# A change to a kernel

A Trainium2 kernel in Tile. Each change is traced through the code before it is run; then its result is given, and at the end why.

## The inputs

From the reference program:

~~~python
kernel_name = 'mk_gps_d2_gnn_r8_40cd40'
~~~

The reference program's inputs, by name, type and shape:

~~~text
x: float32 [1250, 512]
src: int32 [40000]
dst: int32 [40000]
edge_attr_8: float32 [40000, 8]
L0_gnn_Wq: float32 [512, 512]
L0_gnn_bq: float32 [512]
L0_gnn_Wk: float32 [512, 512]
L0_gnn_bk: float32 [512]
L0_gnn_Wv: float32 [512, 512]
L0_gnn_bv: float32 [512]
L0_gnn_Wo: float32 [512, 512]
L0_gnn_bo: float32 [512]
L0_gnn_ln_att_g: float32 [512]
L0_gnn_ln_att_b: float32 [512]
L0_gnn_ln_ff_g: float32 [512]
L0_gnn_ln_ff_b: float32 [512]
L0_gnn_W1: float32 [1024, 512]
L0_gnn_b1: float32 [1024]
L0_gnn_W2: float32 [512, 1024]
L0_gnn_b2: float32 [512]
L0_mix_Wq: float32 [512, 8, 64]
L0_mix_bq: float32 [8, 64]
L0_mix_Wk: float32 [512, 8, 64]
L0_mix_bk: float32 [8, 64]
L0_mix_Wv: float32 [512, 8, 64]
L0_mix_bv: float32 [8, 64]
L0_mix_Wo: float32 [8, 64, 512]
L0_mix_bo: float32 [512]
L0_mix_ln1_scale: float32 [512]
L0_mix_ln1_bias: float32 [512]
L0_mix_W1: float32 [512, 256]
L0_mix_b1: float32 [256]
L0_mix_W2: float32 [256, 512]
L0_mix_b2: float32 [512]
L0_mix_ln2_scale: float32 [512]
L0_mix_ln2_bias: float32 [512]
L0_ffn_ln_g: float32 [512]
L0_ffn_ln_b: float32 [512]
L0_ffn_Wq: float32 [512, 512]
L0_ffn_Wk: float32 [512, 512]
L0_ffn_Wv: float32 [512, 512]
L0_ffn_Wo: float32 [512, 512]
L0_ffn_qn_g: float32 [64]
L0_ffn_kn_g: float32 [64]
L0_ffn_gate_W: float32 [512, 8]
L0_ffn_gate_b: float32 [8]
L0_ffn_W1: float32 [8, 512, 256]
L0_ffn_b1: float32 [8, 256]
L0_ffn_W2: float32 [8, 256, 512]
L0_ffn_b2: float32 [8, 512]
L1_gnn_W_gcn: float32 [512, 512]
L1_gnn_b_gcn: float32 [512]
L1_gnn_W_dense: float32 [512, 512]
L1_gnn_b_dense: float32 [512]
L1_mix_w_qkv: float32 [1536, 512]
L1_mix_w_proj: float32 [512, 512]
L1_mix_b_proj: float32 [512]
L1_mix_w_q: float32 [8, 64]
L1_mix_w_k: float32 [8, 64]
L1_ffn_w_q: float32 [512, 512]
L1_ffn_keys: float32 [8, 256, 2, 32]
L1_ffn_weight_down_embed: float32 [8192, 512]
L1_ffn_weight_up_embed: float32 [8192, 512]
~~~

## The kernel

This version passes the check below. Parts that the changes do not touch are left out, as marked.

~~~python
import math
from contextlib import ExitStack
import numpy as np
import concourse.bass as bass
import concourse.tile as tile
from concourse import mybir
from concourse.masks import make_identity
from concourse._compat import with_exitstack
F32 = mybir.dt.float32
BF16 = mybir.dt.bfloat16
I32 = mybir.dt.int32
U32 = mybir.dt.uint32
AF = mybir.ActivationFunctionType
OP = mybir.AluOpType
AX = mybir.AxisListType
PSUM = bass.MemoryType.PSUM
DRAM = bass.MemoryType.DRAM
SYNC = mybir.DependencyInfo(mybir.DependencyClass.Sync, mybir.DependencyReason.DATA)
P = 128
N = 1250
NP = 1280
NT = NP // P
TAIL = N - (NT - 1) * P
C = 512
KC = C // P
H = 8
D = C // H
E = 40000
EF = E // P
EC = EF + 1
EREM = E - EF * P
B = 3
G = 2 * B
W3 = 3 * (H + 1)
CH = H + 1
NKEY = NP * NP
NB = -(-EC // B)
NROW = NKEY + (G + 1) * P
BIG = 1.0e30
LOWEST = -3.0e38
WSHIFT = 40.0
CHUNKS = ((0, 512), (512, 512), (1024, 256))
GROUPS = ((0, 4), (4, 4), (8, 2))
NEXP = 8
TOPK = 16
NKEYS = 256
# ... lines 47 to 51 left out
):
    COLS[_name] = (sum(n for _, n in COLS.values()), _n)
NCOL = sum(n for _, n in COLS.values())
# ... lines 55 to 58 left out
def tile_gps_layers(ctx: ExitStack, tc: tile.TileContext, a, out):
    nc = tc.nc
    const = ctx.enter_context(tc.tile_pool(name="const", bufs=1))
    s_psum = ctx.enter_context(ExitStack())
    psum = s_psum.enter_context(tc.tile_pool(name="psum", bufs=1, space=PSUM))
    dram = ctx.enter_context(tc.tile_pool(name="dram", bufs=1, space=DRAM))
    def ps_mm(shape=(P, 512), name="mm"):
        return psum.tile(list(shape), F32, tag="mm", bufs=3, name=name)
    def ps_pairs(name):
        return psum.tile([P, B, W3], F32, tag=name, bufs=2 if name == "even" else 1, name=name)
    def ps_tr(shape=(P, 512), name="tr"):
        return psum.tile(list(shape), F32, tag="tr", bufs=2, name=name)
    ident = const.tile([P, P], F32, name="ident")
    make_identity(nc, ident)
# ... lines 73 to 75 left out
    nc.gpsimd.iota(diff, pattern=[[1, P]], base=0, channel_multiplier=-1,
                   allow_small_or_imprecise_dtypes=True)
    tri_t = const.tile([P, P], F32, name="tri_t")
    nc.vector.tensor_scalar(tri_t, diff, 0.0, None, op0=OP.is_ge)
    identb = const.tile([P, P], BF16, name="identb")
    nc.vector.tensor_copy(identb, ident)
    onesb = const.tile([P, P], BF16, name="onesb")
    nc.vector.memset(onesb, 1.0)
    cspread = const.tile([P, 2, P], F32, name="cspread")
    nc.vector.memset(cspread, 0.0)
    for i in range(2):
        for e in range(2):
            r = 64 * i + 32 * e
            nc.vector.memset(cspread[r:r + 1, i, e * D:(e + 1) * D], 1.0)
    cmask = const.tile([P, P], F32, name="cmask")
    nc.vector.tensor_scalar(cmask, diff, 0.0, -BIG, op0=OP.is_gt, op1=OP.mult)
# ... lines 92 to 101 left out
    def load_w(pool, name, kc, n, tag="w", bufs=None, eng=nc.sync):
        t = pool.tile([P, kc, n], F32, tag=tag, name=name, bufs=bufs)
        eng.dma_start(t, a[name].rearrange("(c p) o -> p c o", p=P))
        return t
    def rsqrt(pool, v, shape, eps, name, tag="rs"):
        w = pool.tile(shape, F32, tag=tag + "w", name=name + "w")
        nc.vector.tensor_scalar_add(w, v, eps)
        s = pool.tile(shape, F32, tag=tag + "s", name=name + "s")
        nc.scalar.activation(s, w, AF.Sqrt)
        r = pool.tile(shape, F32, tag=tag + "r", name=name + "r")
        nc.vector.reciprocal(r, s)
        nc.vector.tensor_mul(s, r, r)
        nc.vector.tensor_mul(s, s, w)
        nc.vector.tensor_scalar(s, s, -0.5, 1.5, op0=OP.mult, op1=OP.add)
        nc.vector.tensor_mul(r, r, s)
        return r
    def norm_stats(pool, x_t, eps, name):
        st = pool.tile([P, 6], F32, tag="ln_st", name=name + "st")
        nc.vector.bn_stats(st, x_t)
        mv = pool.tile([P, 2], F32, tag="ln_mv", name=name + "mv")
        nc.vector.bn_aggr(mv, st)
        return mv[:, 0:1], rsqrt(pool, mv[:, 1:2], [P, 1], eps, name)
    def norm(pool, dst, x_t, eps, name):
        m, r = norm_stats(pool, x_t, eps, name)
        nc.vector.tensor_scalar(dst, x_t, m, r, op0=OP.subtract, op1=OP.mult)
    def norm_affine(pool, dst, x_t, eps, g, b, name):
        m, r = norm_stats(pool, x_t, eps, name)
        nc.vector.scalar_tensor_tensor(dst, x_t, m, g, op0=OP.subtract, op1=OP.mult)
        nc.vector.scalar_tensor_tensor(dst, dst, r, b, op0=OP.mult, op1=OP.add)
    def transposed(dst, tiles, t, gain=None, shift=None):
        ps = ps_tr((P, KC, P))
        for c in range(KC):
            nc.tensor.transpose(ps[:, c, :], tiles[:, c * P:(c + 1) * P], ident)
        to = dst[:, :, t * P:(t + 1) * P]
        if gain is None:
            nc.any.tensor_copy(to, ps)
        else:
            for c in range(KC):
                nc.vector.tensor_scalar(to[:, c, :], ps[:, c, :], col(gain, c), col(shift, c),
                                        op0=OP.mult, op1=OP.add)
    def mm(ps, pairs):
        for i, (l, r) in enumerate(pairs):
            nc.tensor.matmul(ps, lhsT=l, rhs=r, start=i == 0, stop=i == len(pairs) - 1)
    def node_mm(ps, xT, t, w, n0=0, n1=C):
        mm(ps, [(xT[:, c, t * P:(t + 1) * P], w[:, c, n0:n1]) for c in range(xT.shape[1])])
    def chan_mm(ps, w, m, xT, c0, cn):
        mm(ps, [(w[:, c, m * P:(m + 1) * P], xT[:, c, c0:c0 + cn]) for c in range(xT.shape[1])])
    adj = dram.tile([NROW, CH], F32, name="adj")
    key_d = dram.tile([EC, P], F32, name="key_d")
    cnt_d = dram.tile([NP, NP], F32, name="cnt_d")
# ... lines 152 to 158 stand in the diff
    s_edge = ctx.enter_context(ExitStack())
    pe = s_edge.enter_context(tc.tile_pool(name="edge", bufs=1, side="right"))
    s_tmp = ctx.enter_context(ExitStack())
    ptmp = s_tmp.enter_context(tc.tile_pool(name="edgetmp", bufs=1, side="right"))
    zrow = pe.tile([P, 1800], F32, name="zrow")
    nc.gpsimd.memset(zrow, 0.0)
    adj_p = adj[0:NKEY, :].rearrange("(p r) c -> p (r c)", p=P)
    step = 16 * 1800
    for z0 in range(0, NKEY * CH // P, step):
        nc.sync.dma_start(adj_p[:, z0:z0 + step].rearrange("p (a f) -> p a f", f=1800),
                            zrow[:, None, :].to_broadcast([P, 16, 1800]))
    nc.sync.dma_start(adj[NKEY:NROW, :].rearrange("(p r) c -> p (r c)", p=P), zrow[:, :(G + 1) * CH])
    def edge_column(name, src, width, dt, fill):
        t = ptmp.tile([P, EC, width] if width > 1 else [P, EC], dt, name=name)
        nc.vector.memset(t[:, EF], fill) if width > 1 else nc.vector.memset(t[:, EF:EC], fill)
        nc.scalar.dma_start(t[:, :EF], src[0:EF * P].rearrange(
            "(p j) k -> p j k" if width > 1 else "(p j) -> p j", j=EF))
        tail = src[EF * P:E]
        nc.scalar.dma_start(t[:EREM, EF] if width > 1 else t[:EREM, EF:EC],
                          tail if width > 1 else tail[:, None])
        return t
    src_i = edge_column("src_i", a["src"], 1, I32, 0)
    dst_i = edge_column("dst_i", a["dst"], 1, I32, 0)
    wgt = edge_column("wgt", a["edge_attr_8"], H, F32, -BIG)
    spare_i = pe.tile([P, G + 1], I32, name="spare_i")
    nc.gpsimd.iota(spare_i, pattern=[[P, G + 1]], base=NKEY, channel_multiplier=1)
# ... lines 185 to 196 stand in the diff
                            spare[:, None, :G].to_broadcast([P, EC // G, G]), op=OP.subtract)
    if whole < EC:
        nc.vector.tensor_tensor(keyrel[:, whole:], key[:, whole:], spare[:, :EC - whole], op=OP.subtract)
    for c0 in range(0, EC, P):
        cn = min(P, EC - c0)
        ps = ps_tr((P, P))
        nc.tensor.transpose(ps[:cn, :], key[:, c0:c0 + cn], ident)
        kt = ptmp.tile([P, P], F32, tag="kt", name="kt", bufs=2)
        nc.vector.tensor_copy(kt[:cn], ps[:cn, :])
        nc.scalar.dma_start(key_d[c0:c0 + cn, :], kt[:cn])
    mx = pe.tile([P, H], F32, name="mx")
    nc.vector.tensor_reduce(mx, wgt.rearrange("p j h -> p h j"), axis=AX.X, op=OP.max)
    ps = ps_tr((P, P))
    nc.tensor.transpose(ps[:H, :], mx, ident)
    mxt = pe.tile([H, 1], F32, name="mxt")
    nc.vector.tensor_reduce(mxt, ps[:H, :], axis=AX.X, op=OP.max)
    ps = ps_tr((P, P))
    nc.tensor.matmul(ps[:, :H], lhsT=mxt[:, 0:1].to_broadcast([H, P]), rhs=ident[:H, :H],
                     start=True, stop=True)
    nc.vector.tensor_scalar(mx, ps[:, :H], -1.0, WSHIFT, op0=OP.mult, op1=OP.add)
    nc.vector.tensor_tensor(wgt, wgt, mx[:, None, :].to_broadcast([P, EC, H]), op=OP.add)
    nc.scalar.activation(wgt, wgt, AF.Exp)
    w3 = pe.tile([P, EC, W3], BF16, name="w3")
    nc.gpsimd.memset(w3, 0.0)
    nc.gpsimd.memset(w3[:, :, H:H + 1], 1.0)
    for i in range(3):
        part = w3[:, :, i * CH:i * CH + H]
        nc.vector.tensor_copy(part, wgt)
        if i < 2:
            nc.vector.tensor_tensor(wgt, wgt, part, op=OP.subtract)
    upto = pe.tile([P, B, P], BF16, name="upto")
    nc.vector.memset(upto, 1.0)
    nc.vector.tensor_scalar(upto[:, B - 1, :], diff, 0.0, None, op0=OP.is_le)
    s_tmp.close()
    pew = s_edge.enter_context(tc.tile_pool(name="edgew", bufs=2, side="right"))
    scattered = []
    def scatter_edges():
        def load_keys(c0):
            cn = min(G + B, EC - c0)
            kr = pew.tile([P, (G + B) * P], F32, name="kr")
            queue = nc.scalar if c0 == 0 else nc.sync
# ... lines 238 to 240 left out
        def add_pairs(acc, eq, n, weights, start):
            for k in range(n):
                nc.tensor.matmul(acc[:, k, :], lhsT=eq[:, k * P:(k + 1) * P], rhs=weights,
                                 start=start and k == 0, stop=True, skip_group_check=True)
        def own(acc, kr, k0, c0, g, cnt, fresh):
            for c in range(g):
                n = (c + 1) * P
                eq = pew.tile([P, B * P], BF16, name="eq", bufs=3)
                nc.vector.scalar_tensor_tensor(
                    eq[:, :n], kr[:, k0 * P:k0 * P + n], key[:, c0 + c:c0 + c + 1],
                    upto[:, B - 1 - c:, :].rearrange("p c x -> p (c x)"), op0=OP.is_equal, op1=OP.mult,
                    accum_out=cnt[:, c:c + 1])
                add_pairs(acc, eq, c + 1, w3[:, c0 + c, :], fresh and c == 0)
        def across(acc, kr, k0, n, c0, g, weights, cnt, fresh):
            for c in range(g):
                eq = pew.tile([P, B * P], BF16, name="eqx", bufs=3)
                nc.vector.tensor_scalar(eq[:, :n * P], kr[:, k0 * P:(k0 + n) * P],
                                        key[:, c0 + c:c0 + c + 1], None, op0=OP.is_equal, op1=OP.add,
                                        accum_out=cnt[:, c:c + 1])
                add_pairs(acc, eq, n, weights(c), fresh and c == 0)
        def scatter(acc, cnt, c0, g, place):
            tot = pew.tile([P, B, CH], F32, name="tot", bufs=NB)
            nc.vector.tensor_reduce(tot[:, :g], acc[:, :g].rearrange("p c (t n) -> p c n t", t=3),
                                    axis=AX.X, op=OP.add)
            row = pew.tile([P, B], F32, name="row")
            nc.vector.scalar_tensor_tensor(row[:, :g], cnt[:, :g], 1.0, keyrel[:, c0:c0 + g],
                                           op0=OP.is_equal, op1=OP.mult)
            idx = pew.tile([P, B], I32, name="idx", bufs=NB)
            nc.vector.tensor_tensor(idx[:, :g], row[:, :g], spare[:, place:place + g], op=OP.add)
            near, cur = (scattered[-1] if scattered else []), []
            for c in range(g):
                st = nc.gpsimd.indirect_dma_start(
                    out=adj, out_offset=bass.IndirectOffsetOnAxis(ap=idx[:, c:c + 1], axis=0),
                    in_=tot[:, c, :], in_offset=None, compute_op=OP.add)
                for x in cur + near:
                    tc.declare_no_dep(st.ins, x.ins, reason="rows of a batch and of the one next to it differ")
                for x in (scattered[-2] if len(scattered) > 1 else []):
                    tc.add_manual_dep(st.ins, x.ins.name, SYNC, reason="rows of batches may agree")
                cur.append(st)
            scattered.append(cur)
        even = None
        for c0 in range(0, EC, G):
            g = min(B, EC - c0)
            o0 = c0 + g
            og = min(B, EC - o0)
            n0 = o0 + og
            ng = min(B, EC - n0)
            kr = load_keys(c0)
            acc = even or ps_pairs("even")
            cnt = pew.tile([P, B], F32, name="cnte")
            own(acc, kr, 0, c0, g, cnt, even is None)
# ... lines 292 to 294 left out
            scatter(acc, cnt, c0, g, 0)
            even = None
            if og:
                odd = ps_pairs("odd")
                own(odd, kr, g, o0, og, cnts[:, 1], True)
                if ng:
                    wx = pew.tile([P, B, W3], BF16, name="wx")
                    nc.vector.scalar_tensor_tensor(
                        wx[:, :og], cnts[:, 0, :og, None].to_broadcast([P, og, W3]), 0.0,
                        w3[:, o0:o0 + og, :], op0=OP.is_equal, op1=OP.mult)
                    even = ps_pairs("even")
                    across(even, kr, g + og, ng, o0, og, lambda c: wx[:, c, :], cnts[:, 2], True)
                cnt = pew.tile([P, B], F32, name="cnto")
                nc.vector.tensor_reduce(cnt[:, :og], cnts[:, :3 if ng else 2, :og].rearrange("p k c -> p c k"),
                                        axis=AX.X, op=OP.add)
                scatter(odd, cnt, o0, og, B)
            yield
    edges = scatter_edges()
    def pump(n):
        for _ in range(n):
            next(edges, None)
    with tc.tile_pool(name="mix", bufs=1) as pm, tc.tile_pool(name="mixw", bufs=2) as pw:
# ... lines 317 to 323 left out
        def row(name):
# ... lines 325 to 344 left out
        va = pm.tile([P, NT, H, D + 1], F32, tag="c", name="va")
        nc.gpsimd.memset(va[:, :, :, D:D + 1], 1.0)
        for t in range(NT):
            ps = ps_mm()
            node_mm(ps, xnT, t, wk)
            nc.vector.tensor_tensor(kp[:, t, :], ps, bke, op=OP.add)
            nc.vector.tensor_scalar_max(kp[:, t, :], kp[:, t, :], eps)
            ps = ps_mm()
            node_mm(ps, xnT, t, wv)
            nc.vector.tensor_tensor(va[:, t, :, :D], ps.rearrange("p (h d) -> p h d", h=H),
                                    row("mix_bv").rearrange("p (h d) -> p h d", h=H), op=OP.add)
            pump(1)
        kv = pm.tile([P, KC, 2, D + 1], F32, name="kv")
        nc.gpsimd.memset(kv, 0.0)
        for j in range(KC):
            ps = ps_mm((P, 2, D + 1), name="kvps")
            for t in range(NT):
                n = TAIL if t == NT - 1 else P
                nc.tensor.matmul(ps, lhsT=kp[:n, t, j * P:(j + 1) * P], rhs=va[:n, t, 2 * j:2 * j + 2, :],
                                 start=t == 0, stop=t == NT - 1)
            nc.any.tensor_copy(kv[:D, j, 0, :], ps[:D, 0, :])
            nc.any.tensor_copy(kv[D:, j, 1, :], ps[D:, 1, :])
            pump(1)
        wq = load_w(pm, "L0_mix_Wq", KC, C, bufs=2)
        qpT = pm.tile([P, KC, NP], F32, tag="c", name="qpT")
        for c0, cn in CHUNKS:
            for m in range(KC):
                ps = ps_mm()
# ... lines 373 to 376 left out
        wo = load_w(pm, "L0_mix_Wo", KC, C, bufs=2)
        w1 = load_w(pm, "L0_mix_W1", KC, 256, bufs=2)
        b2b = rows_bc(pm, a["gnn_rows"][2:3], 1, name="gnn_b2")[:, 0, :]
        nc.vector.tensor_tensor(b2b, row("ln2_b"), b2b, op=OP.add)
        h = pm.tile([P, NT, C], F32, tag="b", name="h")
        hT = pm.tile([P, KC, NP], F32, tag="a", name="hT")
        for t in range(NT):
            tc0 = slice(t * P, (t + 1) * P)
            at = pw.tile([P, H, D], F32, tag="at", name="at")
            rden = pw.tile([P, H], F32, tag="rden", name="rden")
            for i in range(2):
                ps = ps_mm((P, 4, D + 1), name="num")
# ... lines 389 to 391 left out
                nc.vector.reciprocal(rden[:, 4 * i:4 * i + 4], ps[:, :, D])
                nc.vector.tensor_tensor(at[:, 4 * i:4 * i + 4, :], ps[:, :, :D],
                                        rden[:, 4 * i:4 * i + 4, None].to_broadcast([P, 4, D]), op=OP.mult)
            aT = pw.tile([P, KC, P], F32, tag="aT", name="aT")
            transposed(aT, at.rearrange("p h d -> p (h d)"), 0)
            ps = ps_mm()
            node_mm(ps, aT, 0, wo)
            nc.vector.tensor_tensor(h[:, t, :], ps, xn[:, t, :], op=OP.add)
            nc.vector.tensor_tensor(h[:, t, :], h[:, t, :], row("mix_bo"), op=OP.add)
            norm_affine(pw, h[:, t, :], h[:, t, :], 1e-6, row("ln1_s"), row("ln1_b"), "ln1")
            transposed(hT, h[:, t, :], t)
            pump(1)
        w2 = load_w(pm, "L0_mix_W2", 2, C, bufs=2)
        hid = pm.tile([P, 2, NP], F32, tag="c", name="hid")
        for c0, cn in CHUNKS:
            for m in range(2):
                ps = ps_mm()
                chan_mm(ps[:, :cn], w1, m, hT, c0, cn)
                nc.scalar.activation(hid[:, m, c0:c0 + cn], ps[:, :cn], AF.Relu, bias=col("mix_b1", m))
            pump(1)
        for t in range(NT):
            x_t = load_x(t)
            ps = ps_mm()
            node_mm(ps, hid, t, w2)
            f = pw.tile([P, C], F32, tag="f", name="f")
            nc.vector.tensor_tensor(f, ps, h[:, t, :], op=OP.add)
            nc.vector.tensor_tensor(f, f, row("mix_b2"), op=OP.add)
            norm_affine(pw, f, f, 1e-6, row("ln2_s"), b2b, "ln2")
            nc.vector.tensor_tensor(f, f, x_t, op=OP.add)
            nc.sync.dma_start(xm_d[t * P:(t + 1) * P, :], f)
            pump(1)
    def half(e):
        return slice(e * D, (e + 1) * D)
    s_gkv = ctx.enter_context(ExitStack())
    pg = s_gkv.enter_context(tc.tile_pool(name="gkv", bufs=1))
    kT = pg.tile([P, KC, NP], F32, name="kT")
    va = pg.tile([P, NT, C], F32, name="gva")
    with tc.tile_pool(name="gqkv", bufs=2) as pq:
        gbv = rows_bc(pq, a["gnn_rows"][0:2], 2, name="gbv")
        wk = load_w(pq, "gnn_WkT", KC, C, bufs=3)
        wq = load_w(pq, "gnn_WqT", KC, C, bufs=3)
        wv = load_w(pq, "gnn_WvT", KC, C, bufs=3)
        zT = pq.tile([P, KC, NP], F32, name="zT", bufs=1)
        for t in range(NT):
            z = pq.tile([P, C], F32, tag="z", name="z")
            norm(pq, z, xn[:, t, :], 1e-5, "lnz")
            transposed(zT, z, t, "att_g", "att_b")
            xb = pq.tile([P, C], F32, tag="xb", name="xb")
            nc.vector.tensor_tensor(xb, xn[:, t, :], gbv[:, 1, :], op=OP.add)
            nc.scalar.dma_start(xb_d[t * P:(t + 1) * P, :], xb)
        for c0, cn in CHUNKS:
            for m in range(KC):
                ps = ps_mm()
                chan_mm(ps[:, :cn], wk, m, zT, c0, cn)
                nc.vector.tensor_scalar(kT[:, m, c0:c0 + cn], ps[:, :cn], col("gnn_bk", m), None, op0=OP.add)
                ps = ps_mm()
                chan_mm(ps[:, :cn], wq, m, zT, c0, cn)
                qs = pq.tile([P, 512], F32, tag="qs", name="qs", bufs=3)
                nc.scalar.activation(qs[:, :cn], ps[:, :cn], AF.Identity, bias=col("gnn_bq", m))
                nc.sync.dma_start(q_d[:, m, c0:c0 + cn], qs[:, :cn])
                pump(1)
        for t in range(NT):
            ps = ps_mm()
            node_mm(ps, zT, t, wv)
            nc.vector.tensor_tensor(va[:, t, :], ps, gbv[:, 0, :], op=OP.add)
            pump(1)
        pump(EC)
# ... lines 459 to 611 stand in the diff
        return psum.tile(list(shape), F32, tag="acc", bufs=2, name=name)
    pxn = ctx.enter_context(tc.tile_pool(name="xn2", bufs=1))
    X = ctx.enter_context(tc.tile_pool(name="X", bufs=1)).tile([P, NT, C], F32, name="X")
# ... lines 615 to 623 stand in the diff
        for c0, cn in CHUNKS:
            hT = pw.tile([P, 8, 512], F32, tag="hT", name="hT")
            for m in range(8):
                ps = ps_mm()
                chan_mm(ps[:, :cn], w1, m, zT, c0, cn)
                nc.scalar.activation(hT[:, m, :cn], ps[:, :cn], AF.Silu, bias=col("gnn_b1", m))
            for t in range(c0 // P, (c0 + cn) // P):
                xm = pw.tile([P, C], F32, tag="xm", name="xm", bufs=3)
                nc.scalar.dma_start(xm, xm_d[t * P:(t + 1) * P, :])
                ps = ps_mm()
                node_mm(ps, hT, t - c0 // P, w2)
                nc.vector.tensor_tensor(X[:, t, :], ps, X[:, t, :], op=OP.add)
                nc.vector.tensor_tensor(X[:, t, :], X[:, t, :], xm, op=OP.add)
    with tc.tile_pool(name="fy", bufs=1) as py:
        yT = py.tile([P, KC, NP], F32, name="yT")
        s_psum.close()
        with (tc.tile_pool(name="fatt", bufs=1) as pf, tc.tile_pool(name="fattw", bufs=2) as pw,
              tc.tile_pool(name="fpsum", bufs=1, space=PSUM) as psum):
            def ps_pair(name):
                return psum.tile([P, 2, 512], F32, tag="pair", bufs=2, name=name)
            wk = load_w(pf, "L0_ffn_Wk", KC, C, bufs=3)
            wv = load_w(pf, "L0_ffn_Wv", KC, C, bufs=3)
            wq = load_w(pf, "L0_ffn_Wq", KC, C, bufs=3)
            gains = pf.tile([P, 2], F32, name="gains")
            g0 = COLS["qn_g"][0]
            for e in range(2):
                nc.sync.dma_start(gains[e * D:(e + 1) * D, :], a["cols"][:D, g0:g0 + 2])
            nc.vector.tensor_scalar_mul(gains, gains, 8.0)
            hxT = pxn.tile([P, KC, NP], F32, tag="xn", name="hxT")
            qT = pf.tile([P, KC, NP], F32, name="fqT")
            kT = pf.tile([P, KC, NP], F32, name="fkT")
            va = pf.tile([P, NT, C], F32, name="fva")
            sh = pf.tile([P, KC, NP], BF16, name="fsh")
            svs = [pf.tile([P, KC, 2, D], BF16, name=f"fsv{i}") for i in range(2)]
            for sv in svs:
                nc.gpsimd.memset(sv, 0.0)
            def unit_heads(dst, t, w, gain, name):
                ps = psum.tile([P, C], F32, tag="mm", bufs=1, name="mm")
                node_mm(ps, hxT, t, w)
                sq = pw.tile([P, C], F32, tag="sq", name="sq")
                nc.scalar.activation(sq, ps, AF.Square)
                ss = pw.tile([P, H], F32, tag="ss", name="ss")
                nc.vector.tensor_reduce(ss, sq.rearrange("p (h d) -> p h d", h=H), axis=AX.X, op=OP.add)
                r = rsqrt(pw, ss, [P, H], 1e-12, name, tag="l2")
                u = pw.tile([P, H, D], F32, tag="u", name="u")
                nc.vector.tensor_tensor(u, ps.rearrange("p (h d) -> p h d", h=H),
                                        r[:, :, None].to_broadcast([P, H, D]), op=OP.mult)
                pt = ps_pair("ut")
                for m in range(KC):
                    nc.tensor.transpose(pt[:, 0, m * P:(m + 1) * P],
                                        u[:, 2 * m:2 * m + 2, :].rearrange("p h d -> p (h d)"), ident)
                nc.scalar.activation(dst[:, :, t * P:(t + 1) * P],
                                     pt[:, 0, :].rearrange("p (m n) -> p m n", m=KC), AF.Copy, scale=gain)
            for t in range(NT):
                z = pw.tile([P, C], F32, tag="z", name="z")
                norm(pw, z, X[:, t, :], 1e-5, "lna")
                norm(pw, z, z, 1e-5, "lnb")
                pt = ps_pair("hx")
                for c in range(KC):
                    nc.tensor.transpose(pt[:, 0, c * P:(c + 1) * P], z[:, c * P:(c + 1) * P], ident)
                for c in range(KC):
                    nc.vector.tensor_scalar(hxT[:, c, t * P:(t + 1) * P], pt[:, 0, c * P:(c + 1) * P],
                                            col("hx_g", c), col("hx_b", c), op0=OP.mult, op1=OP.add)
                ps = ps_pair("v")
                node_mm(ps[:, 0, :], hxT, t, wv)
                nc.scalar.copy(va[:, t, :], ps[:, 0, :])
                unit_heads(kT, t, wk, gains[:, 1:2], "kn")
                unit_heads(qT, t, wq, gains[:, 0:1], "qn")
            wo = load_w(pf, "L0_ffn_Wo", KC, C, bufs=3)
            def half(e):
                return slice(e * D, (e + 1) * D)
            def find_max(t):
                groups = [(k0, min(512, (t + 1) * P - k0)) for k0 in range(0, (t + 1) * P, 512)]
                ng = len(groups) + 1
                mxc = pw.tile([P, H, ng], F32, tag=f"mxc{ng}", name="mxc")
                for m in range(KC):
                    for i, (k0, kn) in enumerate(groups):
                        st = ps_pair("sc")
                        for e in range(2):
                            nc.tensor.matmul(st[:, e, :kn], lhsT=qT[half(e), m, t * P:(t + 1) * P],
                                             rhs=kT[half(e), m, k0:k0 + kn], start=True, stop=True)
                        last = i == len(groups) - 1
                        n = kn - P if last else kn
                        if n:
                            nc.vector.tensor_reduce(mxc[:, 2 * m:2 * m + 2, i], st[:, :, :n],
                                                    axis=AX.X, op=OP.max)
                        if last:
                            for e in range(2):
                                junk = pw.tile([P, P], BF16, tag="junk", name="junk")
                                for x in ([ng - 1] if n else [i, ng - 1]):
                                    nc.vector.tensor_tensor_reduce(
                                        out=junk, in0=st[:, e, n:kn], in1=cmask, scale=1.0, scalar=LOWEST,
                                        op0=OP.add, op1=OP.max, accum_out=mxc[:, 2 * m + e, x:x + 1])
                mx = pw.tile([P, H], F32, tag="mx", name="mx")
                nc.vector.tensor_reduce(mx, mxc, axis=AX.X, op=OP.max)
                sv = svs[t % 2]
                hi = sv[:, :, :, 0]
                mv = mx.rearrange("p (m e) -> p m e", m=KC)
                nc.vector.tensor_scalar_mul(hi, mv, -1.0)
                nc.vector.scalar_tensor_tensor(sv[:, :, :, 1], mv, -1.0, hi, op0=OP.mult, op1=OP.subtract)
                pt = psum.tile([P, KC, P], BF16, tag="mm", bufs=1, name="shT")
                for m in range(KC):
                    nc.tensor.transpose(pt[:, m, :], sv[:, m].rearrange("p e d -> p (e d)"), identb)
                nc.scalar.copy(sh[:, :, t * P:(t + 1) * P], pt)
            def attend(c0, cn):
                attT = pw.tile([P, KC, 512], F32, tag="attT", name="attT", bufs=1)
                jn = (c0 + cn) // P
                for g in range(2):
                    av = [psum.tile([P, 512], F32, tag="av", bufs=2, name="av") for _ in range(2)]
                    dn = psum.tile([P, 512], F32, tag="dn", bufs=1, name="dn")
                    for j in range(jn):
                        s0 = max(c0, j * P)
                        n = c0 + cn - s0
                        es = []
                        for i in range(2):
                            m = 2 * g + i
                            st = ps_pair("st")
# ... lines 741 to 746 left out
                            ex = pw.tile([P, 2, 512], F32, tag="ex", name="ex", bufs=4)
# ... lines 748 to 753 left out
                        to = slice(s0 - c0, cn)
                        for i in range(2):
                            for e in range(2):
                                hd = 2 * (2 * g + i) + e
# ... lines 758 to 764 left out
                    rd = pw.tile([P, 512], F32, tag="rd", name="rd")
                    nc.vector.reciprocal(rd[:, :cn], dn[:, :cn])
                    for i in range(2):
                        bc = psum.tile([P, 512], F32, tag="mm", bufs=1, name="bc")
                        nc.tensor.matmul(bc[:, :cn], lhsT=cspread[:, i, :], rhs=rd[:, :cn],
                                         start=True, stop=True)
                        bs = pw.tile([P, 512], F32, tag="bs", name="bs")
# ... lines 772 to 781 left out
        psum = s_psum.enter_context(tc.tile_pool(name="psum2", bufs=1, space=PSUM))
        with tc.tile_pool(name="moe", bufs=1) as pf, tc.tile_pool(name="moew", bufs=2) as pw:
# ... lines 784 to 807 left out
            for e in range(NEXP):
# ... lines 809 to 812 left out
                for c0, cn in CHUNKS:
                    hT = pw.tile([P, 2, 512], F32, tag="hT", name="hT", bufs=3)
                    for m in range(2):
                        ps = ps_mm()
                        chan_mm(ps[:, :cn], w1, m, yT, c0, cn)
                        nc.scalar.activation(hT[:, m, :cn], ps[:, :cn], AF.Gelu_apprx_tanh,
                                             bias=col("moe_b1", 2 * e + m))
# ... lines 820 to 824 left out
    with tc.tile_pool(name="l1", bufs=1) as pl, tc.tile_pool(name="l1w", bufs=2) as pw:
# ... lines 826 to 841 left out
        ps = ps_mm()
# ... lines 843 to 921 left out
        ps = ps_tr((P, NT))
# ... lines 923 to 940 left out
    with tc.tile_pool(name="peer", bufs=1) as pl, tc.tile_pool(name="peerw", bufs=2) as pw:
# ... lines 942 to 946 left out
        tiles = {}
# ... lines 948 to 967 left out
        def choose(t):
# ... lines 969 to 971 left out
            for r in range(4):
                for i in range(2):
                    hd = 4 * i + r
# ... lines 975 to 983 left out
            sc = pw.tile([P, H, TOPK, TOPK], F32, tag="sc", name="sc")
# ... lines 985 to 987 left out
        def weigh_experts(t):
            qT, sc = tiles.pop(t)
# ... lines 990 to 994 left out
            ex = pw.tile([P, H, NKEYS], F32, tag="ex", name="ex")
# ... lines 996 to 1001 left out
            den = pw.tile([P, H], F32, tag="den", name="den")
# ... lines 1003 to 1032 left out
def laid_out(i):
# ... lines 1034 to 1037 left out
    def half(x):
        y = np.zeros((P, 1), np.float32)
        y[:D, 0] = x
        return y
# ... lines 1042 to 1091 left out
~~~

## The check

Each version is built for the chip and then run in the instruction-level simulator with its race detector on. The run must end, and the outputs must be finite and agree with the reference within bounds. A version can fail by a data race, a semaphore race, a deadlock, NaN or inf, wrong values, a read of memory that it has not written, or a refusal by the build. The simulator fills memory that was never written with NaN and refuses most reads of bytes that still belong to an earlier tile. Tile gives a tile its slot at its first write; tiles of one tag take their slots in the order in which the code first writes them, while other ready work may be reordered; a deadlock over slots is found when the kernel is built. The race detector takes semaphore waits and drains, with what follows from them, as order. Queue order serves between TensorE's matmuls and transposes, except in the row-tile case below; on another engine it does not order a compute instruction's write after an earlier compute instruction's read, whatever the distance. It also counts as data races, when nothing orders them, two engines on one PSUM bank and 32-partition quadrant, reads included; two matmuls from different row tiles of one tiling mode into one bank and quadrant; and two Pool instructions in which different Q7 cores both read or both write the same 16 partitions, the cores being counted from each operand's start partition. A wait on an engine's compute instruction covers its earlier compute instructions. Most reads of SBUF or PSUM bytes last written under another tensor's name are refused, padding included.

## Change 1, to the kernel above

~~~diff
--- before.py
+++ after.py
@@ -152,7 +152,7 @@
     q_d = dram.tile([P, KC, NP], F32, name="q_d")
     xm_d = dram.tile([NP, C], F32, name="xm_d")
     xb_d = dram.tile([NP, C], F32, name="xb_d")
-    x1_d = dram.tile([NP, C], F32, name="x1_d")
+    att_d = dram.tile([P, KC, NP], F32, name="att_d")
     s_xn = ctx.enter_context(ExitStack())
     pxn = s_xn.enter_context(tc.tile_pool(name="xn", bufs=1, side="right"))
     xn = pxn.tile([P, NT, C], F32, tag="xn", name="xn")
@@ -185,12 +185,12 @@
     spare = pe.tile([P, G + 1], F32, name="spare")
     nc.vector.tensor_copy(spare, spare_i)
     key = pe.tile([P, EC], F32, name="key")
-    srcf = pe.tile([P, EC], F32, name="srcf")
-    nc.vector.tensor_copy(srcf, src_i)
-    nc.vector.tensor_copy(key, dst_i)
-    nc.vector.scalar_tensor_tensor(key, key, float(NP), srcf, op0=OP.mult, op1=OP.add)
+    dstf = pe.tile([P, EC], F32, name="dstf")
+    nc.vector.tensor_copy(dstf, dst_i)
+    nc.vector.tensor_copy(key, src_i)
+    nc.vector.scalar_tensor_tensor(key, key, float(NP), dstf, op0=OP.mult, op1=OP.add)
     nc.vector.tensor_copy(key[EREM:, EF:EC], spare[EREM:, G:G + 1])
-    keyrel = srcf
+    keyrel = dstf
     whole = EC // G * G
     nc.vector.tensor_tensor(keyrel[:, :whole].rearrange("p (s g) -> p s g", g=G),
                             key[:, :whole].rearrange("p (s g) -> p s g", g=G),
@@ -459,153 +459,119 @@
     s_edge.close()
     s_xn.close()
     s_psum.close()
-    SW = 256
-    adj_v = adj[0:NKEY, :].rearrange("(d s) c -> d (s c)", s=NP)
+    adj_v = adj[0:NKEY, :].rearrange("(s d) c -> s (d c)", d=NP)
     with (tc.tile_pool(name="gatt", bufs=1) as pa, tc.tile_pool(name="gattw", bufs=2) as pw,
           tc.tile_pool(name="gpsum", bufs=1, space=PSUM) as psum):
-        def ps_pair(name):
-            return psum.tile([P, 2, 512], F32, tag="pair", bufs=2, name=name)
-        def ps_one(shape=(P, 512), dt=F32, name="one"):
-            return psum.tile(list(shape), dt, tag="one", bufs=1, name=name)
-        wo = load_w(pa, "gnn_WoT", KC, C)
-        svs = [pa.tile([P, KC, 2, D], BF16, name=f"gsv{i}") for i in range(2)]
-        for sv in svs:
-            nc.gpsimd.memset(sv, 0.0)
-        pick = pa.tile([P, 2, 32], F32, name="pick")
-        nc.vector.memset(pick, 0.0)
-        for i in range(2):
-            nc.vector.memset(pick[:, i, i:i + 1], 1.0)
-        pid = pa.tile([P, 1], F32, name="pid")
-        nc.gpsimd.iota(pid, pattern=[[0, 1]], base=0, channel_multiplier=1,
-                       allow_small_or_imprecise_dtypes=True)
-        spread = pa.tile([P, KC, P], F32, name="gspread")
+        spread = pa.tile([H, KC, P], F32, name="gspread")
         for m in range(KC):
             for e in range(2):
+                nc.vector.tensor_copy(spread[:, m, half(e)],
+                                      ident[:H, 2 * m + e:2 * m + e + 1].to_broadcast([H, D]))
+        tiles, scores, weights = {}, {}, {}
+        def ps_one():
+            return psum.tile([P, KC, P], F32, tag="one", bufs=2, name="one")
+        def load_tile(t):
+            sl = pw.tile([P, NP, CH], F32, tag="slab", name="slab")
+            ld = nc.sync.dma_start(sl.rearrange("p d c -> p (d c)"), adj_v[t * P:(t + 1) * P, :])
+            for x in scattered[-2] + scattered[-1]:
+                tc.add_manual_dep(ld.ins, x.ins.name, SYNC, reason="all edges are in")
+            q = pw.tile([P, KC, P], F32, tag="q", name="q")
+            nc.sync.dma_start(q, q_d[:, :, t * P:(t + 1) * P])
+            tiles[t] = [sl, q]
+        def count(t):
+            cnt = pa.tile([P, NP], F32, name="cnt")
+            nc.scalar.copy(cnt, tiles[t][0][:, :, H])
+            nc.scalar.dma_start(cnt_d[t * P:(t + 1) * P, :], cnt)
+            none = pw.tile([P, NP], BF16, tag="none", name="none")
+            nc.vector.tensor_scalar(none, cnt, 0.0, -BIG, op0=OP.is_equal, op1=OP.mult)
+            den = pw.tile([P, H], F32, tag="den", name="den")
+            tiles[t] += [none, den]
+        def score(t, m):
+            q = tiles[t][1]
+            sc = [psum.tile([P, 3 * 512], F32, tag="sc", bufs=2, name="sc") for _ in range(2)]
+            for d0, dn in CHUNKS:
+                for e in range(2):
+                    nc.tensor.matmul(sc[e][:, d0:d0 + dn], lhsT=q[half(e), m, :], rhs=kT[half(e), m, d0:d0 + dn],
+                                     start=True, stop=True)
+            scores[t, m] = sc
+        def exponentials(t, m):
+            none, sc, exs = tiles[t][2], scores.pop((t, m)), []
+            low = pw.tile([P, 2], F32, tag="low", name="low")
+            for e in range(2):
+                ex = pw.tile([P, NP], F32, tag="ex", name="ex", bufs=4)
+                nc.vector.tensor_tensor_reduce(
+                    out=ex, in0=sc[e][:, :NP], in1=none, scale=-0.125, scalar=-LOWEST,
+                    op0=OP.add, op1=OP.min, accum_out=low[:, e:e + 1])
+                exs.append(ex)
+            nc.vector.scalar_tensor_tensor(low, low, 0.01 * BIG, low, op0=OP.is_lt, op1=OP.mult)
+            for e in range(2):
+                nc.scalar.activation(exs[e], exs[e], AF.Exp, bias=low[:, e:e + 1], scale=-1.0)
+            scores[t, m] = exs
+        def weigh(t, m):
+            sl, den = tiles[t][0], tiles[t][3]
+            exs = scores.pop((t, m))
+            for e in range(2):
                 hd = 2 * m + e
-                nc.vector.tensor_scalar(spread[:, m, half(e)], pid.to_broadcast([P, D]),
-                                        float(32 * (hd % 4) + hd // 4), None, op0=OP.is_equal)
-        def load_slabs(s0):
-            slabs = []
+                nc.vector.scalar_tensor_tensor(exs[e], exs[e], 1.0, sl[:, :, hd], op0=OP.mult, op1=OP.mult,
+                                               accum_out=den[:, hd:hd + 1])
+            weights[t, m] = exs
+        def turn(t, m):
+            turned = []
+            for ex in weights.pop((t, m)):
+                wT = pw.tile([P, NT, P], F32, tag="wT", name="wT", bufs=4)
+                for d0, dn in GROUPS:
+                    ps = ps_one()
+                    for k in range(dn):
+                        nc.tensor.transpose(ps[:, k, :], ex[:, (d0 + k) * P:(d0 + k + 1) * P], ident)
+                    nc.scalar.copy(wT[:, d0:d0 + dn, :], ps[:, :dn])
+                turned.append(wT)
+            weights[t, m] = turned
+        def values(t, m):
+            if m == 0:
+                tiles[t].append(pw.tile([P, KC, P], F32, tag="attT", name="attT"))
+            attT, turned = tiles[t][4], weights.pop((t, m))
+            av = ps_one()
             for d in range(NT):
-                sl = pw.tile([P, SW, CH], F32, tag="slab", name="slab", bufs=11)
-                ld = nc.sync.dma_start(sl.rearrange("p s c -> p (s c)"),
-                                       adj_v[d * P:(d + 1) * P, s0 * CH:(s0 + SW) * CH])
-                for x in scattered[-2] + scattered[-1]:
-                    tc.add_manual_dep(ld.ins, x.ins.name, SYNC, reason="all edges are in")
-                slabs.append(sl)
-            return slabs
-        def find_max(s0, slabs):
-            q = pw.tile([P, KC, SW], F32, tag="q", name="q")
-            nc.scalar.dma_start(q, q_d[:, :, s0:s0 + SW])
-            sh = pw.tile([P, KC, SW], BF16, tag="sh", name="sh")
-            for i in range(SW // P):
-                t = s0 // P + i
-                mine = slice(i * P, (i + 1) * P)
-                cnt = pa.tile([P, NP], F32, name="cnt")
-                none = pw.tile([P, NP], BF16, tag="none", name="none")
-                mxc = pw.tile([P, H, len(CHUNKS)], F32, tag="mxc", name="mxc")
-                for g, (d0, dn) in enumerate(GROUPS):
-                    ps = ps_one((P, 4, P), name="cntps")
-                    for k in range(dn):
-                        nc.tensor.transpose(ps[:, k, :], slabs[d0 + k][:, mine, H], ident)
-                    to = slice(d0 * P, (d0 + dn) * P)
-                    nc.scalar.copy(cnt[:, to], ps.rearrange("p d x -> p (d x)")[:, :dn * P])
-                    nc.vector.tensor_scalar(none[:, to], cnt[:, to], 0.0, -BIG, op0=OP.is_equal, op1=OP.mult)
-                    for m in range(KC):
-                        st = ps_pair("sc")
-                        for e in range(2):
-                            nc.tensor.matmul(st[:, e, :dn * P], lhsT=q[half(e), m, mine],
-                                             rhs=kT[half(e), m, to], start=True, stop=True)
-                        for e in range(2):
-                            junk = pw.tile([P, 512], BF16, tag="junk", name="junk")
-                            nc.vector.tensor_tensor_reduce(
-                                out=junk[:, :dn * P], in0=st[:, e, :dn * P], in1=none[:, to], scale=1.0,
-                                scalar=LOWEST, op0=OP.add, op1=OP.max,
-                                accum_out=mxc[:, 2 * m + e, g:g + 1])
-                nc.scalar.dma_start(cnt_d[t * P:(t + 1) * P, :], cnt)
-                mx = pw.tile([P, H], F32, tag="mx", name="mx")
-                nc.vector.tensor_reduce(mx, mxc, axis=AX.X, op=OP.max)
-                nc.vector.scalar_tensor_tensor(mx, mx, -0.1 * BIG, mx, op0=OP.is_gt, op1=OP.mult)
-                sv = svs[i]
-                hi = sv[:, :, :, 0]
-                mv = mx.rearrange("p (m e) -> p m e", m=KC)
-                nc.vector.tensor_scalar_mul(hi, mv, -1.0)
-                nc.vector.scalar_tensor_tensor(sv[:, :, :, 1], mv, -1.0, hi, op0=OP.mult, op1=OP.subtract)
-                pt = ps_one((P, KC, P), BF16, "shT")
-                for m in range(KC):
-                    nc.tensor.transpose(pt[:, m, :], sv[:, m].rearrange("p e d -> p (e d)"), identb)
-                nc.scalar.copy(sh[:, :, mine], pt)
-            return q, sh
-        def attend(s0, slabs, q, sh):
-            avs = [psum.tile([P, 2, SW], F32, tag="av", bufs=2, name="av") for _ in range(2)]
-            dn = psum.tile([P, SW], F32, tag="dn", bufs=1, name="dn")
-            for d in range(0, NT, 2):
-                for g in range(2):
-                    exs = []
-                    for i in range(2):
-                        m = 2 * g + i
-                        st = ps_pair("st")
-                        for e in range(2):
-                            nc.tensor.matmul(st[:, e, :], lhsT=onesb[half(e), :],
-                                             rhs=sh[half(e), m, None, :].to_broadcast([D, 2, SW]),
-                                             start=True, stop=False, skip_group_check=True)
-                        for k in range(2):
-                            for e in range(2):
-                                nc.tensor.matmul(st[:, e, k * SW:(k + 1) * SW],
-                                                 lhsT=kT[half(e), m, (d + k) * P:(d + k + 1) * P],
-                                                 rhs=q[half(e), m, :], start=False, stop=k == 1,
-                                                 skip_group_check=True)
-                        ex = pw.tile([P, 2, SW, 2], F32, tag="ex", name="ex", bufs=3)
-                        nc.scalar.activation(ex.rearrange("p k s e -> p e (k s)"), st, AF.Exp, scale=0.125)
-                        for k in range(2):
-                            nc.vector.scalar_tensor_tensor(ex[:, k], ex[:, k], 2.0,
-                                                           slabs[d + k][:, :, 2 * m:2 * m + 2],
-                                                           op0=OP.min, op1=OP.mult)
-                        exs.append(ex)
-                    for i in range(2):
-                        for k in range(2):
-                            for e in range(2):
-                                hd = 2 * (2 * g + i) + e
-                                nc.tensor.matmul(avs[g][half(e), i, :],
-                                                 lhsT=va[:, d + k, hd * D:(hd + 1) * D], rhs=exs[i][:, k, :, e],
-                                                 start=d + k == 0 and i == 0, stop=d + k == NT - 1,
-                                                 skip_group_check=True)
-                    for k in range(2):
-                        for i in range(2):
-                            for e in range(2):
-                                r = 64 * i + 32 * e
-                                nc.tensor.matmul(dn[r:r + 32, :], lhsT=pick[:, g, :], rhs=exs[i][:, k, :, e],
-                                                 start=d + k == 0 and g == 0,
-                                                 stop=d + k == NT - 1 and g == 1, skip_group_check=True)
-            rd = pw.tile([P, SW], F32, tag="rd", name="rd")
-            nc.scalar.copy(rd, dn)
-            nc.vector.scalar_tensor_tensor(rd, rd, 0.0, rd, op0=OP.is_equal, op1=OP.add)
-            nc.vector.reciprocal(rd, rd)
-            attT = pa.tile([P, KC, SW], F32, name="attT")
+                for e in range(2):
+                    hd = 2 * m + e
+                    nc.tensor.matmul(av[half(e), 0, :], lhsT=va[:, d, hd * D:(hd + 1) * D], rhs=turned[e][:, d, :],
+                                     start=d == 0, stop=d == NT - 1)
+            nc.scalar.copy(attT[:, m, :], av[:, 0, :])
+        def finish(t):
+            den, attT = tiles.pop(t)[3:]
+            nc.vector.scalar_tensor_tensor(den, den, 0.0, den, op0=OP.is_equal, op1=OP.add)
+            nc.vector.reciprocal(den, den)
+            ps = ps_one()
+            nc.tensor.transpose(ps[:H, 0, :], den, ident)
+            rd = pw.tile([H, P], F32, tag="rd", name="rd")
+            nc.scalar.copy(rd, ps[:H, 0, :])
+            ps = ps_one()
             for m in range(KC):
-                bc = ps_one(name="bc")
-                nc.tensor.matmul(bc[:, :SW], lhsT=spread[:, m, :], rhs=rd, start=True, stop=True)
-                bs = pw.tile([P, SW], F32, tag="bs", name="bs")
-                nc.scalar.copy(bs, bc[:, :SW])
-                nc.vector.tensor_tensor(attT[:, m, :], avs[m // 2][:, m % 2, :], bs, op=OP.mult)
-            for i in range(SW // P):
-                t = s0 // P + i
-                x1 = pw.tile([P, C], F32, tag="x1", name="x1")
-                nc.scalar.dma_start(x1, xb_d[t * P:(t + 1) * P, :])
-                ps = ps_one()
-                node_mm(ps, attT, i, wo)
-                nc.vector.tensor_tensor(x1, ps, x1, op=OP.add)
-                nc.sync.dma_start(x1_d[t * P:(t + 1) * P, :], x1)
-        slabs = load_slabs(0)
-        qsh = find_max(0, slabs)
-        for s0 in range(0, NP, SW):
-            nxt = s0 + SW < NP
-            now, nqsh = slabs, qsh
-            if nxt:
-                slabs = load_slabs(s0 + SW)
-            attend(s0, now, *nqsh)
-            if nxt:
-                qsh = find_max(s0 + SW, slabs)
+                nc.tensor.matmul(ps[:, m, :], lhsT=spread[:, m, :], rhs=rd, start=True, stop=True)
+            nc.vector.tensor_tensor(attT, attT, ps, op=OP.mult)
+            nc.scalar.dma_start(att_d[:, :, t * P:(t + 1) * P], attT)
+        load_tile(0)
+        steps = [(t, m) for t in range(NT) for m in range(KC)]
+        n = len(steps)
+        score(*steps[0])
+        for i in range(n + 2):
+            if i < n:
+                t, m = steps[i]
+                if m == 0:
+                    if t + 1 < NT:
+                        load_tile(t + 1)
+                    count(t)
+                exponentials(t, m)
+            if i > 1:
+                turn(*steps[i - 2])
+            if i + 1 < n:
+                score(*steps[i + 1])
+            if i > 1:
+                values(*steps[i - 2])
+                if steps[i - 2][1] == KC - 1:
+                    finish(steps[i - 2][0])
+            if 0 < i <= n:
+                weigh(*steps[i - 1])
     s_gkv.close()
     psum = s_psum.enter_context(tc.tile_pool(name="psum2", bufs=1, space=PSUM))
     def ps_acc(shape=(P, 512), name="acc"):
@@ -615,9 +581,16 @@
     with tc.tile_pool(name="gff", bufs=1) as pf, tc.tile_pool(name="gffw", bufs=2) as pw:
         w1 = load_w(pf, "gnn_W1T", KC, 1024, tag="w1")
         w2 = load_w(pf, "gnn_W2T", 8, C, tag="w2")
+        wo = load_w(pf, "gnn_WoT", KC, C)
         zT = pf.tile([P, KC, NP], F32, name="zT2")
         for t in range(NT):
-            nc.sync.dma_start(X[:, t, :], x1_d[t * P:(t + 1) * P, :])
+            attT = pw.tile([P, KC, P], F32, tag="attT", name="attT")
+            nc.sync.dma_start(attT, att_d[:, :, t * P:(t + 1) * P])
+            xb = pw.tile([P, C], F32, tag="xb", name="xb")
+            nc.scalar.dma_start(xb, xb_d[t * P:(t + 1) * P, :])
+            ps = ps_mm()
+            node_mm(ps, attT, 0, wo)
+            nc.vector.tensor_tensor(X[:, t, :], ps, xb, op=OP.add)
             z = pw.tile([P, C], F32, tag="z", name="z")
             norm(pw, z, X[:, t, :], 1e-5, "lnf")
             transposed(zT, z, t, "ff_g", "ff_b")
~~~

### Trace

1. Hunks in order.
 - DRAM: `x1_d` [NP, C] goes, `att_d` [P, KC, NP] comes.
 - Keys: `srcf` becomes `dstf`; key = src*1280 + dst; `keyrel = dstf`.
 - Attention block: `adj_v` is indexed by source; tags slab, q, none, den, low, ex, wT, attT, rd, and PSUM tags sc and one. Work runs per source tile t and head pair m.
 - gff: `wo` is loaded here, `attT` and `xb` are loaded per tile, and X is computed instead of loaded.

2. Keys. `tensor_copy(key, src_i)`, then key*1280 + dstf. The largest real key is 1249*1280+1249 = 1599969, below 2^24 and below NKEY = 1638400. EREM = 40000-312*128 = 64, so the spare keys of partitions 64.. are still written afterwards. Do the no-dependency declarations between scatters rest on key order? `own` and `across` compare keys for equality only. Swapping src and dst is one-to-one on pairs, so equal keys stay equal.

3. Orientation. `"(s d) c -> s (d c)"` puts source on the partitions, giving `sl[s, d, c]`. The removed code transposed a [d, s] slab and wrote [s, d] into `cnt_d`. The new `cnt = sl[:, :, H]` is [s, d] directly, in the same rows. The unprinted readers of `cnt_d` therefore get the old layout.

4. Slab load order. `load_tile` adds Sync dependencies on `scattered[-2] + scattered[-1]`. `pump(EC)` has exhausted the generator by then, so these are the last two batches. Each batch depends on the one two before it, so both chains are covered.

5. PSUM space. sc is 3*512*4 = 6144 B, three banks, twice: 6. one is 4*128*4 = 2048 B, twice: 2. The total is exactly 8. `s_psum.close()` precedes the pool and psum2 opens after the `with`. Chunks 0..511, 512..1023 and 1024..1279 each stay in one bank.

6. SBUF. slab 46080*2 = 92160; q 4096; none 5120; ex 20480; wT 20480; attT 4096; rd 1024; spread 2048; cnt 5120: about 154.6 KB. The removed block held 11*9216 = 101376 for slabs alone, plus q 8192, sh 4096, none 5120, ex 12288, wo 8192, cnt 5120, attT 4096, x1 4096 and smaller tiles, above 160 KB. The phase shrinks. gff gains 8192+4096+4096 and sums to about 154 KB with X and the later xn slot, plus constants.

7. Slots: can a first write wait on something that needs it?
 - slab, bufs 2: at i = 4 (t=1, m=0), `load_tile(2)` needs slab 0's slot, whose last reader `weigh(0,3)` is emitted at the end of that same trip. That reader needs ex of (0,3) and den, nothing of slab 2, and releases are built from all accessors before scheduling. The load only waits.
 - ex, bufs 4: `exponentials` of step i takes the pair of step i-2, read last by `turn(i-2)`, emitted just after it. `turn(i-2)` needs `weigh(i-2)` (trip i-1), wT slots read last by `values(i-4)`, and one slots. None needs ex of step i.
 - sc: `score(i+1)` waits on the reduces of `exponentials(i)`, which wait on `turn(i-2)`; that chain goes backward only.
 - one: six tiles from turn, then av, then two in finish; each is freed by a copy or multiply that needs no later tile of the tag.
 - den(t) is first written in trip 4t+1; den(t-2) ended in trip 4(t-1)+1. No cycle appears.

8. Python state. First trip, i=0: `count(0)` extends tiles[0] to four entries, exponentials, score(0,1). Trip 2: turn(0,0), then values appends attT as index 4. Trip 5: values(0,3), finish(0), where `[3:]` gives den and attT; `weigh(0,3)` ran in trip 4. Trips n and n+1 (40, 41) drain turn(9,2) and turn(9,3), and weigh(9,3) falls in trip 40. All names are set.

9. Scores. `sc[e]` takes K=64 matmuls from rows 64e, each e in its own banks, so no two row tiles meet in a bank. A slot swap between trips is ordered by the DVE read. The reduce reads one PSUM operand across three banks, which the Trainium skill's advanced details allow in one instruction; `none` is in SBUF.

10. Is the softmax unchanged? With the result scaled after op0, ex = -0.125*(s + mask), and the minimum is -max/8. Masked entries are +1.25e29. `low < 1e28` keeps real minima and zeroes a row without edges. exp(-ex + low) = exp((s-max)/8) ≤ 1, and masked entries give 0. The opposite reading, scale on in0 alone, would make masked entries the minimum; scale was 1.0 before, so printed lines do not decide, but the -1.0 on Exp and the test against 0.01*BIG fit only the first reading.

11. Sum. In `weigh`, accum_out must add: `own` uses the same instruction with mult and `scatter` tests its output as a match count equal to 1, so it adds. A zero den becomes 1 in finish; padded sources give finite zeros.

12. `values`: `av[half(e), 0, :]`, two accumulation groups interleaved over d in one bank, each with start at d=0, without `skip_group_check`. Does e=1's start erase e=0's bits? The Trainium skill on PSUM gives the zero region as bank × written quadrants: quadrants 0-1 against 2-3. Sums survive. Whether the group check is coarser is not printed. K is 128 for both, so one row tile.

13. finish. The transpose of den [128, 8] writes ps[:8]. spread[h, m, half(e)] = ident[h, 2m+e], all starting at partition 0. K=8 matmuls write four complete groups in disjoint columns of a bank. The multiply reads a single PSUM operand. Channel m*128 + 64e + j equals hd*64 + j, matching wo's `(c p)`.

14. gff. `att_d` is written wholly by ten finishes before the reads, under Tile's tracking. `node_mm(ps, attT, 0, wo)` plus xb equals the old x1, so X is written before `norm` reads it. Any unprinted readers of `x1_d` cannot be examined.

15. Forecast. No fault was followed to an end. The riskiest new access is the interleaved pair in `av`, closed by `half(e)` placing the groups in separate quadrants; next is ex reuse, closed by turn(i-2) depending on nothing of step i. The scale placement and the group check leave some doubt. A pass is expected.

Verdict before the run: it passes the check (chance of passing: 77 in 100).

### Result

The version passed the check. It also gave the right result on a Trainium2 chip.

## Why change 1 passed

A near version failed with a data race:

~~~text
PsumBankConflict: PSUM bank conflict (core 0): PE WRITE(sc_6917) and the earlier PE WRITE(sc_6917) both use PSUM bank 2, partitions 0-31, and nothing orders them: the earlier instruction is PE instruction #3704 and engine PE is only synchronized with PE instructions through #3703. PSUM collision: two Tensor Engine matmuls from different row tiles (stationary operands at SBUF partitions 0 and 64, tiling mode 64x128) write the same PSUM bank quadrant (partitions 0-127 and 0-127) without ordering. The PE array runs different row tiles of one tiling mode concurrently; on trn2 this is NRT error 1004 (PSUM_COLLISION) at 4 or more fp32 columns per matmul and silently wrong sums at 1-2 columns.
[cut]
~~~

From that version to this one (the hunks that bear on the fault; 3 others are left out):

~~~diff
--- before.py
+++ after.py
@@ -487,11 +489,9 @@
         def score(t, m):
             q = tiles[t][1]
-            sc = psum.tile([P, 2 * NP], F32, tag="sc", name="sc")
-            mms = []
-            for e, d0, dn in ((0, 1024, 256), (1, 256, 512), (0, 0, 512), (1, 768, 512), (0, 512, 512), (1, 0, 256)):
-                mm_ = nc.tensor.matmul(sc[:, e * NP + d0:e * NP + d0 + dn], lhsT=q[half(e), m, :],
-                                       rhs=kT[half(e), m, d0:d0 + dn], start=True, stop=True, skip_group_check=True)
-                mms.append(mm_.ins)
-            tc.add_manual_dep(mms[5], mms[0].name, SYNC, reason="row tiles of one bank")
+            sc = [psum.tile([P, 3 * 512], F32, tag="sc", bufs=2, name="sc") for _ in range(2)]
+            for d0, dn in CHUNKS:
+                for e in range(2):
+                    nc.tensor.matmul(sc[e][:, d0:d0 + dn], lhsT=q[half(e), m, :], rhs=kT[half(e), m, d0:d0 + dn],
+                                     start=True, stop=True)
             scores[t, m] = sc
         def exponentials(t, m):
@@ -501,5 +501,5 @@
                 ex = pw.tile([P, NP], F32, tag="ex", name="ex", bufs=4)
                 nc.vector.tensor_tensor_reduce(
-                    out=ex, in0=sc[:, e * NP:(e + 1) * NP], in1=none, scale=-0.125, scalar=-LOWEST,
+                    out=ex, in0=sc[e][:, :NP], in1=none, scale=-0.125, scalar=-LOWEST,
                     op0=OP.add, op1=OP.min, accum_out=low[:, e:e + 1])
                 exs.append(ex)
~~~

Riskiest place: `score`. Its K=64 matmuls on `half(0)` and `half(1)` come from SBUF partitions 0 and 64, two row tiles, each writing all 128 partitions. The deciding rule stands in the PSUM skill page, the check and the message: different row tiles of one tiling mode must not write one bank and quadrant unordered, and queue order does not serve there.

The passing code gives each `e` its own `psum.tile([P, 3 * 512], ...)`: 6144 bytes, three whole banks. Reusing a slot waits for the VectorE reduce of the previous scores.

The near version packed both into `[P, 2 * NP]`, 10240 bytes, five banks. Columns 1024 to 1535 share one bank: `(0, 1024, 256)` writes 1024 to 1279 and `(1, 0, 256)` writes 1280 to 1535. These are `mms[0]` and `mms[5]`; likely they are the reported pair, since bank 2 and partitions 0 and 64 fit, though the message names no source lines. The `add_manual_dep` between them left no sufficient order: the engine was synchronized only through #3703, the earlier matmul being #3704. Why is not printed. The page and message agree on harm; that version on a chip: not run.

The trace in hindsight. The forecast was right. Step 9 decided it: "each e in its own banks, so no two row tiles meet in a bank", supported by step 5's count of 6 + 2 = 8 banks. Step 10 rested partly on a guess, that the -0.125 scale applies after the mask is added; step 12 left the group check open. The passing simulator run, with its correct values, settles both for this kernel. Step 7 examined the slots without ScalarE's order between `exponentials` and the copies in `turn`; the passing build shows no deadlock. Left-out readers of `cnt_d` caused no failure.

To carry over. When matmuls of one tiling mode with operands at SBUF partitions 0 and 64 write score tiles, divide each tile's column ranges by the 512-column fp32 bank and check that no bank and quadrant receives both row tiles unless a wait or an explicit drain stands between them.
